# First version of a raw-engine DLRM tower: embedding gather, 496 bilinear pair interactions in split float32r, strip sums and a three-layer MLP, with hand-written semaphores

A Trainium2 kernel in raw Bass, reviewed for correctness before it was run.

## The reference

~~~python
import numpy as np
import jax
import jax.numpy as jnp
def _softmax(x, axis=-1):
    return jax.nn.softmax(x, axis=axis)
def _gelu(x):
    return jax.nn.gelu(x, approximate=True)
def _silu(x):
    return jax.nn.silu(x)
def _sigmoid(x):
    return jax.nn.sigmoid(x)
def _layernorm(x, axis=-1, eps=1e-05):
    m = jnp.mean(x, axis=axis, keepdims=True)
    v = jnp.var(x, axis=axis, keepdims=True)
    return (x - m) / jnp.sqrt(v + eps)
def _scatter_add(tgt, idx, src, axis=0):
    return tgt.at[idx].add(src)
def _segment_sum(src, seg, n):
    return jax.ops.segment_sum(src, seg, n)
kernel_name = 'mk_dlrm_tower_d1_rec_r8_18a944'
def setup_inputs(seed: int=0):
    np.random.seed(seed)
    _w = jnp.asarray
    def _rec_inputs():
        import jax
        import jax.numpy as jnp
        _tk = jax.random.key(seed)
        dense_ctx = jax.random.normal(jax.random.fold_in(_tk, 190), (512, 16), jnp.float32)
        ids = jnp.stack([jax.random.randint(jax.random.fold_in(_tk, 200 + f), (512,), 0, v, jnp.int32) for f, v in enumerate([1250, 12500, 1250, 1250, 1000, 1250, 12500, 1000, 1000, 12500, 12500, 125000, 125000, 125000, 12500, 1250, 1000, 1250, 1250, 1250, 12500, 12500, 1250, 1250, 1250, 1000, 1250, 1250, 1250, 1000, 1250, 1000])], axis=1)
        tbl_0 = 0.05 * jax.random.normal(jax.random.fold_in(_tk, 500 + 0), (1250, 64), jnp.float32)
        tbl_1 = 0.05 * jax.random.normal(jax.random.fold_in(_tk, 500 + 1), (12500, 64), jnp.float32)
        tbl_2 = 0.05 * jax.random.normal(jax.random.fold_in(_tk, 500 + 2), (1250, 64), jnp.float32)
        tbl_3 = 0.05 * jax.random.normal(jax.random.fold_in(_tk, 500 + 3), (1250, 64), jnp.float32)
        tbl_4 = 0.05 * jax.random.normal(jax.random.fold_in(_tk, 500 + 4), (1000, 64), jnp.float32)
        tbl_5 = 0.05 * jax.random.normal(jax.random.fold_in(_tk, 500 + 5), (1250, 64), jnp.float32)
        tbl_6 = 0.05 * jax.random.normal(jax.random.fold_in(_tk, 500 + 6), (12500, 64), jnp.float32)
        tbl_7 = 0.05 * jax.random.normal(jax.random.fold_in(_tk, 500 + 7), (1000, 64), jnp.float32)
        tbl_8 = 0.05 * jax.random.normal(jax.random.fold_in(_tk, 500 + 8), (1000, 64), jnp.float32)
        tbl_9 = 0.05 * jax.random.normal(jax.random.fold_in(_tk, 500 + 9), (12500, 64), jnp.float32)
        tbl_10 = 0.05 * jax.random.normal(jax.random.fold_in(_tk, 500 + 10), (12500, 64), jnp.float32)
        tbl_11 = 0.05 * jax.random.normal(jax.random.fold_in(_tk, 500 + 11), (125000, 64), jnp.float32)
        tbl_12 = 0.05 * jax.random.normal(jax.random.fold_in(_tk, 500 + 12), (125000, 64), jnp.float32)
        tbl_13 = 0.05 * jax.random.normal(jax.random.fold_in(_tk, 500 + 13), (125000, 64), jnp.float32)
        tbl_14 = 0.05 * jax.random.normal(jax.random.fold_in(_tk, 500 + 14), (12500, 64), jnp.float32)
        tbl_15 = 0.05 * jax.random.normal(jax.random.fold_in(_tk, 500 + 15), (1250, 64), jnp.float32)
        tbl_16 = 0.05 * jax.random.normal(jax.random.fold_in(_tk, 500 + 16), (1000, 64), jnp.float32)
        tbl_17 = 0.05 * jax.random.normal(jax.random.fold_in(_tk, 500 + 17), (1250, 64), jnp.float32)
        tbl_18 = 0.05 * jax.random.normal(jax.random.fold_in(_tk, 500 + 18), (1250, 64), jnp.float32)
        tbl_19 = 0.05 * jax.random.normal(jax.random.fold_in(_tk, 500 + 19), (1250, 64), jnp.float32)
        tbl_20 = 0.05 * jax.random.normal(jax.random.fold_in(_tk, 500 + 20), (12500, 64), jnp.float32)
        tbl_21 = 0.05 * jax.random.normal(jax.random.fold_in(_tk, 500 + 21), (12500, 64), jnp.float32)
        tbl_22 = 0.05 * jax.random.normal(jax.random.fold_in(_tk, 500 + 22), (1250, 64), jnp.float32)
        tbl_23 = 0.05 * jax.random.normal(jax.random.fold_in(_tk, 500 + 23), (1250, 64), jnp.float32)
        tbl_24 = 0.05 * jax.random.normal(jax.random.fold_in(_tk, 500 + 24), (1250, 64), jnp.float32)
        tbl_25 = 0.05 * jax.random.normal(jax.random.fold_in(_tk, 500 + 25), (1000, 64), jnp.float32)
        tbl_26 = 0.05 * jax.random.normal(jax.random.fold_in(_tk, 500 + 26), (1250, 64), jnp.float32)
        tbl_27 = 0.05 * jax.random.normal(jax.random.fold_in(_tk, 500 + 27), (1250, 64), jnp.float32)
        tbl_28 = 0.05 * jax.random.normal(jax.random.fold_in(_tk, 500 + 28), (1250, 64), jnp.float32)
        tbl_29 = 0.05 * jax.random.normal(jax.random.fold_in(_tk, 500 + 29), (1000, 64), jnp.float32)
        tbl_30 = 0.05 * jax.random.normal(jax.random.fold_in(_tk, 500 + 30), (1250, 64), jnp.float32)
        tbl_31 = 0.05 * jax.random.normal(jax.random.fold_in(_tk, 500 + 31), (1000, 64), jnp.float32)
        _rk = jax.random.fold_in(_tk, 7)
        W_top1 = 0.0441942 * jax.random.normal(jax.random.fold_in(_tk, 801), (512, 512), jnp.float32)
        W_top2 = 0.0441942 * jax.random.normal(jax.random.fold_in(_tk, 802), (512, 256), jnp.float32)
        W_top3 = 0.0625 * jax.random.normal(jax.random.fold_in(_tk, 803), (256, 1), jnp.float32)
        b_top1 = jnp.zeros((512,), jnp.float32)
        b_top2 = jnp.zeros((256,), jnp.float32)
        return (dense_ctx, ids, tbl_0, tbl_1, tbl_2, tbl_3, tbl_4, tbl_5, tbl_6, tbl_7, tbl_8, tbl_9, tbl_10, tbl_11, tbl_12, tbl_13, tbl_14, tbl_15, tbl_16, tbl_17, tbl_18, tbl_19, tbl_20, tbl_21, tbl_22, tbl_23, tbl_24, tbl_25, tbl_26, tbl_27, tbl_28, tbl_29, tbl_30, tbl_31, W_top1, b_top1, W_top2, b_top2, W_top3)
    dense_ctx, ids, tbl_0, tbl_1, tbl_2, tbl_3, tbl_4, tbl_5, tbl_6, tbl_7, tbl_8, tbl_9, tbl_10, tbl_11, tbl_12, tbl_13, tbl_14, tbl_15, tbl_16, tbl_17, tbl_18, tbl_19, tbl_20, tbl_21, tbl_22, tbl_23, tbl_24, tbl_25, tbl_26, tbl_27, tbl_28, tbl_29, tbl_30, tbl_31, W_top1, b_top1, W_top2, b_top2, W_top3 = _rec_inputs()
    def _L0_rec_setup():
        import jax, jax.numpy as jnp
        import numpy as np
        BATCH = 1024
        NUM_FIELDS = 32
        EMBED_DIM = 64
        NUM_IX = NUM_FIELDS * (NUM_FIELDS - 1) // 2
        key = jax.random.key(seed)
        kx, kk = jax.random.split(key)
        x = jax.random.normal(kx, (BATCH, NUM_FIELDS, EMBED_DIM), dtype=jnp.float32)
        fan = EMBED_DIM + EMBED_DIM
        limit = float(np.sqrt(6.0 / fan))
        kernel = jax.random.uniform(kk, (EMBED_DIM, NUM_IX, EMBED_DIM), dtype=jnp.float32, minval=-limit, maxval=limit)
        return {'x': x, 'kernel': kernel}
    _L0_rec_all = _L0_rec_setup()
    _L0_rec_in = {k: v for k, v in _L0_rec_all.items() if k in ('kernel',)}
    del _L0_rec_all
    return {'dense_ctx': dense_ctx, 'ids': ids, 'tbl_0': tbl_0, 'tbl_1': tbl_1, 'tbl_2': tbl_2, 'tbl_3': tbl_3, 'tbl_4': tbl_4, 'tbl_5': tbl_5, 'tbl_6': tbl_6, 'tbl_7': tbl_7, 'tbl_8': tbl_8, 'tbl_9': tbl_9, 'tbl_10': tbl_10, 'tbl_11': tbl_11, 'tbl_12': tbl_12, 'tbl_13': tbl_13, 'tbl_14': tbl_14, 'tbl_15': tbl_15, 'tbl_16': tbl_16, 'tbl_17': tbl_17, 'tbl_18': tbl_18, 'tbl_19': tbl_19, 'tbl_20': tbl_20, 'tbl_21': tbl_21, 'tbl_22': tbl_22, 'tbl_23': tbl_23, 'tbl_24': tbl_24, 'tbl_25': tbl_25, 'tbl_26': tbl_26, 'tbl_27': tbl_27, 'tbl_28': tbl_28, 'tbl_29': tbl_29, 'tbl_30': tbl_30, 'tbl_31': tbl_31, 'W_top1': W_top1, 'b_top1': b_top1, 'W_top2': W_top2, 'b_top2': b_top2, 'W_top3': W_top3, 'L0_rec_kernel': _L0_rec_in['kernel']}
def reference(dense_ctx, ids, tbl_0, tbl_1, tbl_2, tbl_3, tbl_4, tbl_5, tbl_6, tbl_7, tbl_8, tbl_9, tbl_10, tbl_11, tbl_12, tbl_13, tbl_14, tbl_15, tbl_16, tbl_17, tbl_18, tbl_19, tbl_20, tbl_21, tbl_22, tbl_23, tbl_24, tbl_25, tbl_26, tbl_27, tbl_28, tbl_29, tbl_30, tbl_31, W_top1, b_top1, W_top2, b_top2, W_top3, L0_rec_kernel):
    import jax
    import jax.numpy as jnp
    def _L0_rec_ref(x, kernel):
        import jax, jax.numpy as jnp
        import numpy as np
        BATCH = 1024
        NUM_FIELDS = 32
        EMBED_DIM = 64
        NUM_IX = NUM_FIELDS * (NUM_FIELDS - 1) // 2
        num_fields = x.shape[1]
        row, col = np.triu_indices(num_fields, k=1)
        p = x[:, row]
        q = x[:, col]
        out = jnp.einsum('bni,oni,bno->bn', p, kernel, q)
        return out
    e = jnp.stack([tbl_0[ids[:, 0]], tbl_1[ids[:, 1]], tbl_2[ids[:, 2]], tbl_3[ids[:, 3]], tbl_4[ids[:, 4]], tbl_5[ids[:, 5]], tbl_6[ids[:, 6]], tbl_7[ids[:, 7]], tbl_8[ids[:, 8]], tbl_9[ids[:, 9]], tbl_10[ids[:, 10]], tbl_11[ids[:, 11]], tbl_12[ids[:, 12]], tbl_13[ids[:, 13]], tbl_14[ids[:, 14]], tbl_15[ids[:, 15]], tbl_16[ids[:, 16]], tbl_17[ids[:, 17]], tbl_18[ids[:, 18]], tbl_19[ids[:, 19]], tbl_20[ids[:, 20]], tbl_21[ids[:, 21]], tbl_22[ids[:, 22]], tbl_23[ids[:, 23]], tbl_24[ids[:, 24]], tbl_25[ids[:, 25]], tbl_26[ids[:, 26]], tbl_27[ids[:, 27]], tbl_28[ids[:, 28]], tbl_29[ids[:, 29]], tbl_30[ids[:, 30]], tbl_31[ids[:, 31]]], axis=1)
    z = _L0_rec_ref(e, L0_rec_kernel)
    z = z.reshape(z.shape[0], -1)
    h = jnp.concatenate([z, dense_ctx], axis=1)
    h = jnp.maximum(h @ W_top1 + b_top1, 0.0)
    h = jnp.maximum(h @ W_top2 + b_top2, 0.0)
    y = h @ W_top3
    return y
_drawn_inputs = setup_inputs
def setup_inputs(seed=0):
    import zlib
    import numpy as np
    out = dict(_drawn_inputs(seed))
    spreads = {'b_top1': (0.0, 0.1), 'b_top2': (0.0, 0.1)}
    factors = {}
    for name, (base, spread) in spreads.items():
        noise = np.random.default_rng([zlib.crc32(name.encode()), seed]).standard_normal(out[name].shape)
        drawn = base * np.exp(spread * noise) if base else spread * noise
        out[name] = jnp.asarray(drawn.astype(out[name].dtype))
    for name, factor in factors.items():
        out[name] = (out[name] * factor).astype(out[name].dtype)
    return out
~~~

## The kernel

A first version; none has passed the check yet.

The kernel gathers 32 embedding fields by indirect DMA. It transposes each field on TensorE and keeps a hi and a lo float32r half, so that two one-pass matmuls per block of two field pairs give nearly fp32 products. VectorE multiplies each result by the partner fields, and selector matmuls sum the products into four 32-row strips of one PSUM bank, already laid out as the contraction rows of the first MLP layer. Five engine programs run a common unit schedule over small rings, so that gathers, kernel splits, matmuls and products overlap.

~~~python
from contextlib import ExitStack
import numpy as np
import concourse.bass as bass
from concourse import mybir
from concourse.alu_op_type import AluOpType as ALU
F32, F32R, I32 = mybir.dt.float32, mybir.dt.float32r, mybir.dt.int32
ACT = mybir.ActivationFunctionType
P = 128
BATCH, FIELDS, EMBED = 512, 32, 64
DENSE, HID1, HID2 = 16, 512, 256
NB = BATCH // P
GROUPS = FIELDS // 2
PSUM_BANKS, BANK = 8, 512
BLOCKS = [(j, pair) for j in range(1, FIELDS) for pair in range((j + 1) // 2)]
NBLOCKS = len(BLOCKS)
UNIT = 2
UNITS = [(j, pair, min(UNIT, (j + 1) // 2 - pair)) for j in range(1, FIELDS)
         for pair in range(0, (j + 1) // 2, UNIT)]
NUNITS = len(UNITS)
FIRST_BLOCK = [sum(u[2] for u in UNITS[:k]) for k in range(NUNITS + 1)]
UNITS_THROUGH = [sum(u[0] <= j for u in UNITS) for j in range(FIELDS)]
CHUNK = 64
CHUNKS = NBLOCKS // CHUNK
STRIPS = 4
SEL_W = 62
K_GROUP = 16
K_GROUPS = NBLOCKS // K_GROUP
K_STAGES = 3
K_RING = 8
M_RING = 3
T_RING = 3
P_RING = 6
LAG = 2
EARLY = 10
def unit_of_block(t):
    return next(k for k in range(NUNITS) if FIRST_BLOCK[k + 1] > t)
OPERANDS_AFTER = {-1: [0, 1]}
for _f in range(2, FIELDS):
    _last = UNITS_THROUGH[_f - 1] - 1
    _first = UNITS_THROUGH[_f - 2]
    OPERANDS_AFTER.setdefault(_last if _f <= EARLY else (_first + _last) // 2, []).append(_f)
SPLIT_AFTER = {-1: [0, 1]}
for _g in range(2, K_GROUPS):
    _at = UNITS_THROUGH[_g - 1] - 1 if _g < K_RING else unit_of_block(K_GROUP * (_g - K_RING + 1) + 8)
    SPLIT_AFTER.setdefault(_at, []).append(_g)
def tower(nc, ids, tables, kernel_t, consts, w1, dense_t, b1, w2, b2, w3, y):
    ctx = ExitStack()
    with ctx:
        def sb(name, shape, dt=F32):
            return ctx.enter_context(nc.sbuf_tensor(name, shape, dt))
        def ps(name, shape):
            return ctx.enter_context(nc.psum_tensor(name, shape, F32))
        def sem(name):
            return ctx.enter_context(nc.semaphore(name))
        idx = sb("idx", [P, FIELDS * NB], I32)
        rows = sb("rows", [P, FIELDS, NB, EMBED])
        const = sb("const", [P, P + SEL_W])
        identity, selector = const[:, 0:P], const[:, P:P + SEL_W]
        rows_twice = sb("rows_twice", [P, 2, NB, 2, EMBED])
        e_pair = sb("e_pair", [P, GROUPS, BATCH])
        e_hi = sb("e_hi", [P, M_RING, BATCH], F32R)
        e_lo = sb("e_lo", [P, M_RING, BATCH], F32R)
        k_stage = sb("k_stage", [P, K_STAGES, K_GROUP // 2, P])
        k_split = sb("k_split", [P, K_RING * K_GROUP // 2, 2, P], F32R)
        prod = sb("prod", [P, P_RING, UNIT * BATCH])
        z_sb = sb("z_sb", [P, CHUNKS, BATCH])
        dense_sb = sb("dense_sb", [P, BATCH])
        w1_sb = sb("w1_sb", [P, CHUNKS + 1, HID1])
        w2_sb = sb("w2_sb", [P, HID1 // P, HID2])
        w3_sb = sb("w3_sb", [P, HID2 // P])
        b1_sb = sb("b1_sb", [P, HID1 // P])
        b2_sb = sb("b2_sb", [P, HID2 // P])
        h1_sb = rows[:, 0:8].rearrange("p (m f) t e -> p m (f t e)", m=4)
        h2_sb = rows[:, 8:12].rearrange("p (m f) t e -> p m (f t e)", m=2)
        y_sb = rows[0:1, 12:14].rearrange("p f t e -> p (f t e)")
        t_ps = ps("t_ps", [P, T_RING * UNIT, BANK])
        tr_ps = ps("tr_ps", [P, NB, P])
        z_ps = ps("z_ps", [P, BANK])
        ids_arrived = sem("ids_arrived")
        const_arrived = sem("const_arrived")
        weights_arrived = sem("weights_arrived")
        rows_arrived = [sem(f"rows_arrived_{f}") for f in range(FIELDS)]
        k_arrived = [sem(f"k_arrived_{s}") for s in range(K_STAGES)]
        k_hi_done = sem("k_hi_done")
        k_lo_done = sem("k_lo_done")
        doubled = sem("doubled")
        transposed = sem("transposed")
        e_hi_done = sem("e_hi_done")
        e_pair_done = sem("e_pair_done")
        e_lo_done = sem("e_lo_done")
        t_done = sem("t_done")
        prod_done = sem("prod_done")
        summed = sem("summed")
        z_done = sem("z_done")
        h1_ready, h1_act = sem("h1_ready"), sem("h1_act")
        h2_ready, h2_act = sem("h2_ready"), sem("h2_act")
        y_ready, y_done, y_stored = sem("y_ready"), sem("y_done"), sem("y_stored")
        block = ctx.enter_context(nc.Block())
        def halves(g):
            ring = (g % K_RING) * (K_GROUP // 2)
            at = slice(ring, ring + K_GROUP // 2)
            return g % K_STAGES, at, ((slice(0, 64), slice(64, 128), 0), (slice(64, 128), slice(0, 64), 1))
        def freed_units(g):
            return unit_of_block(K_GROUP * (g - K_RING + 1) - 1) + 1
        @block.sync
        def _(sp):
            sp.dma_start(idx[:], ids).then_inc(ids_arrived, 16)
            sp.dma_start(const[:], consts).then_inc(const_arrived, 16)
            for g in range(K_GROUPS):
                if g >= K_STAGES:
                    sp.wait_ge(k_lo_done, 2 * (g - K_STAGES + 1))
                n = K_GROUP // 2
                sp.dma_start(k_stage[:, g % K_STAGES], kernel_t[:, g * n:(g + 1) * n, :]).then_inc(
                    k_arrived[g % K_STAGES], 16)
                if g == K_STAGES:
                    for dst, src in ((w1_sb, w1), (w2_sb, w2), (w3_sb, w3), (b1_sb, b1), (b2_sb, b2),
                                     (dense_sb, dense_t)):
                        sp.dma_start(dst[:], src).then_inc(weights_arrived, 16)
            sp.wait_ge(y_done, 1)
            sp.dma_start(y, y_sb).then_inc(y_stored, 16)
            sp.wait_ge(y_stored, 16)
        @block.gpsimd
        def _(pool):
            pool.wait_ge(ids_arrived, 16)
            for f in range(FIELDS):
                for t in range(NB):
                    at = f * NB + t
                    nc.gpsimd.indirect_dma_start(
                        out=rows[:, f, t, :], out_offset=None, in_=tables[f],
                        in_offset=bass.IndirectOffsetOnAxis(ap=idx[:, at:at + 1], axis=0),
                    ).then_inc(rows_arrived[f], 16)
        @block.scalar
        def _(act):
            def operands(f):
                act.wait_ge(rows_arrived[f], 16 * NB)
                if f >= 2:
                    act.wait_ge(transposed, f - 1)
                nc.scalar.copy(rows_twice[:, f % 2],
                               rows[:, f].unsqueeze(2).broadcast_to([P, NB, 2, EMBED])).then_inc(doubled, 1)
                act.wait_ge(transposed, f + 1)
                half = slice(64 * (f % 2), 64 * (f % 2) + 64)
                nc.scalar.copy(e_pair[half, f // 2, :], tr_ps[half].rearrange("p t b -> p (t b)")).then_inc(
                    e_pair_done, 1)
                if f >= 1:
                    if f > M_RING:
                        act.wait_ge(t_done, UNITS_THROUGH[f - M_RING])
                    nc.scalar.copy(e_hi[:, f % M_RING, :], tr_ps[:].rearrange("p t b -> p (t b)")).then_inc(
                        e_hi_done, 1)
            def split(g):
                stage, at, parts = halves(g)
                act.wait_ge(k_arrived[stage], 16 * (g // K_STAGES + 1))
                if g >= K_RING:
                    act.wait_ge(t_done, freed_units(g))
                for here, _, col in parts:
                    nc.scalar.copy(k_split[here, at, col, :], k_stage[here, stage]).then_inc(k_hi_done, 1)
            for k in range(-1, NUNITS):
                for g in SPLIT_AFTER.get(k, ()):
                    split(g)
                for f in OPERANDS_AFTER.get(k, ()):
                    operands(f)
                done = FIRST_BLOCK[max(k - LAG, 0)] // CHUNK
                before = FIRST_BLOCK[max(k - 1 - LAG, 0)] // CHUNK
                for c in range(before, done):
                    act.wait_ge(summed, (c + 1) * CHUNK // STRIPS)
                    nc.scalar.copy(z_sb[:, c, :], z_ps[:]).then_inc(z_done, 1)
            act.wait_ge(summed, NBLOCKS // STRIPS)
            nc.scalar.copy(z_sb[:, CHUNKS - 1, :], z_ps[:]).then_inc(z_done, 1)
            act.wait_ge(weights_arrived, 16 * 6)
            for m in range(0, HID1 // P, 2):
                act.wait_ge(h1_ready, m + 1)
                nc.scalar.activation(h1_sb[:, m, :], t_ps[:, m, :], ACT.Relu, bias=b1_sb[:, m:m + 1]).then_inc(
                    h1_act, 1)
            act.wait_ge(h2_ready, 1)
            nc.scalar.activation(h2_sb[:, 0, :], t_ps[:, 4, :], ACT.Relu, bias=b2_sb[:, 0:1]).then_inc(h2_act, 1)
            act.wait_ge(y_ready, 1)
            nc.scalar.copy(y_sb, z_ps[0:1, :]).then_inc(y_done, 1)
        @block.vector
        def _(dve):
            def operands(f):
                if f >= 1:
                    dve.wait_ge(e_hi_done, f)
                    nc.vector.tensor_tensor(
                        e_lo[:, f % M_RING, :], tr_ps[:].rearrange("p t b -> p (t b)"),
                        e_hi[:, f % M_RING, :].bitcast(F32), ALU.subtract).then_inc(e_lo_done, 1)
            def split(g):
                stage, at, parts = halves(g)
                for n, (here, there, col) in enumerate(parts):
                    dve.wait_ge(k_hi_done, 2 * g + n + 1)
                    nc.vector.tensor_tensor(k_split[there, at, col, :], k_stage[here, stage],
                                            k_split[here, at, col, :].bitcast(F32),
                                            ALU.subtract).then_inc(k_lo_done, 1)
            for k in range(-1, NUNITS):
                if k >= 0:
                    j, pair, n = UNITS[k]
                    if pair + n == (j + 1) // 2 or pair == 0:
                        dve.wait_ge(e_pair_done, min(2 * (pair + n), j + 1))
                    if k >= P_RING:
                        dve.wait_ge(summed, -(-FIRST_BLOCK[k - P_RING + 1] // STRIPS))
                    dve.wait_ge(t_done, k + 1)
                    bank = UNIT * (k % T_RING)
                    nc.vector.tensor_tensor(
                        prod[:, k % P_RING, 0:n * BATCH], t_ps[:, bank:bank + n, :].rearrange("p n b -> p (n b)"),
                        e_pair[:, pair:pair + n, :].rearrange("p n b -> p (n b)"), ALU.mult).then_inc(prod_done, 1)
                for f in OPERANDS_AFTER.get(k, ()):
                    operands(f)
                for g in SPLIT_AFTER.get(k, ()):
                    split(g)
            dve.wait_ge(weights_arrived, 16 * 6)
            for m in range(1, HID1 // P, 2):
                dve.wait_ge(h1_ready, m + 1)
                nc.vector.tensor_scalar(h1_sb[:, m, :], t_ps[:, m, :], b1_sb[:, m:m + 1], 0.0, ALU.add,
                                        ALU.max).then_inc(h1_act, 1)
            dve.wait_ge(h2_ready, 2)
            nc.vector.tensor_scalar(h2_sb[:, 1, :], t_ps[:, 5, :], b2_sb[:, 1:2], 0.0, ALU.add,
                                    ALU.max).then_inc(h2_act, 1)
        @block.tensor
        def _(pe):
            def transpose(f):
                if f >= 1:
                    pe.wait_ge(e_pair_done, f)
                if f >= 2:
                    pe.wait_ge(e_lo_done, f - 1)
                pe.wait_ge(doubled, f + 1)
                for t in range(NB):
                    last = nc.tensor.transpose(tr_ps[:, t, :], rows_twice[:, f % 2, t].rearrange("p h e -> p (h e)"),
                                               identity)
                last.then_inc(transposed, 1)
            def sum_up(first):
                chunk, within = divmod(first, CHUNK)
                if chunk and not within:
                    pe.wait_ge(z_done, chunk)
                pe.wait_ge(prod_done, unit_of_block(first + STRIPS - 1) + 1)
                r = within // STRIPS
                for s in range(STRIPS):
                    k = unit_of_block(first + s)
                    col = (first + s - FIRST_BLOCK[k]) * BATCH
                    last = nc.tensor.matmul(
                        z_ps[32 * s:32 * s + 32, :], selector[:, SEL_W - 32 - 2 * r:SEL_W - 2 * r],
                        prod[:, k % P_RING, col:col + BATCH], start=(within == 0),
                        stop=(within == CHUNK - STRIPS))
                last.then_inc(summed, 1)
            pe.wait_ge(const_arrived, 16)
            sums = 0
            for k in range(-1, NUNITS):
                if k >= 0:
                    j, pair, n = UNITS[k]
                    if pair == 0:
                        pe.wait_ge(e_lo_done, j)
                    if k >= T_RING:
                        pe.wait_ge(prod_done, k - T_RING + 1)
                    for i in range(n):
                        t = FIRST_BLOCK[k] + i
                        if t % K_GROUP == 0:
                            pe.wait_ge(k_lo_done, 2 * (t // K_GROUP + 1))
                        tile = k_split[:, t // 2 % (K_RING * K_GROUP // 2), t % 2, :]
                        bank = t_ps[:, UNIT * (k % T_RING) + i, :]
                        nc.tensor.matmul(bank, tile, e_hi[:, j % M_RING, :], start=True, stop=False)
                        last = nc.tensor.matmul(bank, tile, e_lo[:, j % M_RING, :], start=False, stop=True)
                    last.then_inc(t_done, 1)
                for f in OPERANDS_AFTER.get(k, ()):
                    transpose(f)
                while sums + STRIPS <= FIRST_BLOCK[max(k - LAG + 1, 0)]:
                    sum_up(sums)
                    sums += STRIPS
            while sums < NBLOCKS:
                sum_up(sums)
                sums += STRIPS
            pe.wait_ge(weights_arrived, 16 * 6)
            pe.wait_ge(z_done, CHUNKS)
            for m in range(HID1 // P):
                cols = slice(m * P, (m + 1) * P)
                nc.tensor.matmul(t_ps[:, m, :], w1_sb[:, CHUNKS, cols], dense_sb[:], start=True, stop=False)
                for c in range(CHUNKS):
                    last = nc.tensor.matmul(t_ps[:, m, :], w1_sb[:, c, cols], z_sb[:, c, :], start=False,
                                            stop=(c == CHUNKS - 1))
                last.then_inc(h1_ready, 1)
            pe.wait_ge(h1_act, HID1 // P)
            for m in range(HID2 // P):
                for c in range(HID1 // P):
                    last = nc.tensor.matmul(t_ps[:, 4 + m, :], w2_sb[:, c, m * P:(m + 1) * P], h1_sb[:, c, :],
                                            start=(c == 0), stop=(c == HID1 // P - 1))
                last.then_inc(h2_ready, 1)
            pe.wait_ge(h2_act, HID2 // P)
            for c in range(HID2 // P):
                last = nc.tensor.matmul(z_ps[0:1, :], w3_sb[:, c:c + 1], h2_sb[:, c, :], start=(c == 0),
                                        stop=(c == HID2 // P - 1))
            last.then_inc(y_ready, 1)
def kernel(**inputs):
    import concourse.bacc as bacc
    from concourse.bass_utils import run_bass_kernel_spmd
    pair_index = {}
    for i in range(FIELDS):
        for j in range(i + 1, FIELDS):
            pair_index[i, j] = len(pair_index)
    ids = np.asarray(inputs["ids"]).reshape(NB, P, FIELDS).transpose(1, 2, 0).reshape(P, FIELDS * NB)
    k_in = np.asarray(inputs["L0_rec_kernel"])
    w1_in = np.asarray(inputs["W_top1"])
    k_t = np.zeros((P, NBLOCKS // 2, 2, EMBED), k_in.dtype)
    w1 = np.zeros((CHUNKS + 1, P, HID1), w1_in.dtype)
    for t, (j, pair) in enumerate(BLOCKS):
        for h in range(2):
            i = 2 * pair + h
            if i < j:
                n = pair_index[i, j]
                k_t[64 * (t % 2):64 * (t % 2) + 64, t // 2, h, :] = k_in[:, n, :]
                within = t % CHUNK
                w1[t // CHUNK, 32 * (within % STRIPS) + 2 * (within // STRIPS) + h] = w1_in[n]
    w1[CHUNKS, 0:DENSE] = w1_in[len(pair_index):]
    dense_in = np.asarray(inputs["dense_ctx"])
    dense_t = np.zeros((P, BATCH), dense_in.dtype)
    dense_t[0:DENSE] = dense_in.T
    consts = np.zeros((P, P + SEL_W), np.float32)
    consts[:, 0:P] = np.eye(P)
    consts[0:64, P + 30] = 1.0
    consts[64:128, P + 31] = 1.0
    arrays = {
        "ids": ids,
        **{f"table_{f}": np.asarray(inputs[f"tbl_{f}"]) for f in range(FIELDS)},
        "kernel_t": k_t.reshape(P, NBLOCKS // 2, 2 * EMBED),
        "consts": consts,
        "w1": w1.transpose(1, 0, 2),
        "dense_t": dense_t,
        "b1": np.asarray(inputs["b_top1"]).reshape(HID1 // P, P).T,
        "w2": np.asarray(inputs["W_top2"]).reshape(HID1 // P, P, HID2).transpose(1, 0, 2),
        "b2": np.asarray(inputs["b_top2"]).reshape(HID2 // P, P).T,
        "w3": np.asarray(inputs["W_top3"]).reshape(HID2 // P, P).T,
    }
    arrays = {n: np.ascontiguousarray(a) for n, a in arrays.items()}
    nc = bacc.Bacc("TRN2", target_bir_lowering=False, num_devices=1)
    ap = {n: nc.dram_tensor(n, a.shape, mybir.dt.from_np(a.dtype), kind="ExternalInput").ap()
          for n, a in arrays.items()}
    y = nc.dram_tensor("y", (1, BATCH), F32, kind="ExternalOutput").ap()
    tower(nc, ap["ids"], [ap[f"table_{f}"] for f in range(FIELDS)], ap["kernel_t"], ap["consts"], ap["w1"],
          ap["dense_t"], ap["b1"], ap["w2"], ap["b2"], ap["w3"], y)
    result = run_bass_kernel_spmd(nc, [arrays], core_ids=[0])
    return np.asarray(result.results[0]["y"]).reshape(BATCH, 1)
~~~

## The check

The check is the build for the chip, then a run in the instruction-level simulator with its race detector on. The run must end, and the outputs must be finite and agree with the reference within bounds. The ways it can end:

A. it passes
B. a data race: two accesses to the same memory (SBUF, PSUM or DRAM) that nothing orders, a PSUM bank conflict among them
C. a semaphore race: a wait that different increments can meet, or an increment or clear that is not ordered with a wait and can change what the wait sees
D. deadlock or hang: instructions wait on each other for ever, whether the build finds the cycle, the simulator stops, or the run times out
E. NaN or inf turns up in an output or on the way
F. wrong values: finite, but they differ from the reference by more than the check allows
G. a read of memory that was never written or still holds another tile's data, or an access out of bounds
H. the build refuses the kernel: no space, an operand or instruction that the hardware rules do not allow, or a check of the builder such as low-precision accumulation
I. the chip stops the program with an error

## The review, before the run

**Counts.** `BLOCKS` has 2·(1+…+15)+16 = 256 entries. That makes 136 units, 4 chunks and 16 kernel groups. PSUM is 6 + 1 + 1 = 8 banks. SBUF comes to about 210.2 KB per partition against about 212,800 bytes, which is tight but fits. About 56 semaphores are used.

**tr_ps.** PE writes it. ACT reads it for `e_pair` and `e_hi`, and DVE reads it for `e_lo`. The next transpose waits for `e_pair_done >= f` and `e_lo_done >= f-1`, and `e_lo` itself waits for `e_hi_done`. ACT and DVE therefore never read the bank at the same time.

**rows_twice.** The ring is two deep. Field f waits for `transposed >= f-1`, so transpose f-2 has finished.

**e_hi / e_lo, ring of 3.** ACT waits for `t_done >= UNITS_THROUGH[f - M_RING]` from f=4. Field 0 has no `e_hi`, so f=3 takes a fresh slot. DVE inherits the order through `e_hi_done`. DVE's older read of `e_hi` is covered because PE waits for `e_lo_done >= j` before the units of j.

**e_pair.** DVE waits only at the first and last unit of each j. A middle unit needs at most 2·((j+1)//2)−2 fields, and the last wait of j−1 already covered 2·(j//2). Example: at j=9 the middle unit reads fields 4..7, and j=8 waited for 8.

**t_ps and prod.** Unit k reuses its banks after `prod_done >= k-2`. A `prod` slot is reused after `ceil(FIRST_BLOCK[k-5]/4)` sums, which covers unit k−6 exactly. PE reaches those sums by iteration k−1 using products that DVE has already made, so there is no cycle.

**k_stage / k_split.** DMA g waits for `k_lo_done >= 2*(g-2)`, so both engines have read the stage. For g ≥ 8, ACT waits for `freed_units(g)`. For g=8 this is 10 units, and the split runs after unit 14. Hi and lo land on opposite halves, and t//2 % 64 matches the ring. ACT's hi write for column 1 may overlap in time with DVE's lo write for column 0. The bytes are interleaved but disjoint.

**z_ps.** ACT copies chunk c at the iteration where `FIRST_BLOCK[k-2]` reaches 64(c+1). PE first needs `z_done` at iteration k+1 or later. The loop copies chunks 0–2 and the tail copies chunk 3. Each strip is its own quadrant, so the four `start` flags clear separate zero regions, as the Trainium skill's PSUM page states.

**Semaphores with several producers.** `rows_arrived[f]` (64), `weights_arrived` (96) and `h1_act` (4) are waited for only at their full totals. Each `k_arrived[s]` has one DMA in flight.

**Aliases.** `h1_sb`, `h2_sb` and `y_sb` reuse `rows`. The ACT reads reach DVE through `doubled`, then PE, then `h1_ready`.

**Layout.** The kernel is indexed [o, n, i], and o is the contraction. The selector slice puts half h at row 2r+h, which matches the `w1` row 32·(within%4)+2·(within//4)+h. The dummy half (i=j) has zero kernel values and zero weights, but its `e_pair` data is written. The 496 pair rows and 16 dense rows make 512.

**Numerics.** (k_hi+k_lo)·(e_hi+e_lo) keeps nearly fp32 accuracy. The strip sums and MLP are plain fp32. float32r operands are written as float32r by ACT and DVE.

**Engine rules.** No DVE instruction has two PSUM inputs. The two SBUF inputs of `split` start on the same partition, and only the output moves to the other half. GpSimd and DMA never touch PSUM.

**Least trusted.** The output `z_ps[32 * s:32 * s + 32, :]` at s=3 starts at partition 96 with an fp32 operand and no explicit tile position. The Trainium skill's TensorE page lists 96 among the legal column starts, so the remaining doubt is whether the builder infers it. The SBUF margin of about 2.7 KB comes next.

Chances: A 0.72, B 0.05, C 0.02, D 0.03, E 0.01, F 0.04, G 0.02, H 0.10, I 0.01.

Forecast: A

## The result

The version passed the check.

## Why

One run is shown and it passed. No earlier try or run with a part left out is printed, so each slip below is worked from the code and not run.

**One transposition bank.** `tr_ps` is one bank, written by PE and read by ACT and DVE.
- ACT copies `e_pair` first and `e_hi` second. DVE starts `e_lo` only after `dve.wait_ge(e_hi_done, f)`.
- The next transpose waits for `pe.wait_ge(e_pair_done, f)` and `pe.wait_ge(e_lo_done, f - 1)`.
- With the two ACT copies swapped, `e_hi_done` would fire before the `e_pair` read. ACT and DVE would then read the bank with nothing between them.

**The accumulator bank.** `z_ps` is drained by ACT between chunks.
- `FIRST_BLOCK[36]` is 64, so ACT copies chunk 0 in its trip k=38, after `act.wait_ge(summed, (c + 1) * CHUNK // STRIPS)`.
- `FIRST_BLOCK[38]` is 68, so PE opens chunk 1 in its trip k=39, behind `pe.wait_ge(z_done, chunk)`.
- No operand step falls between these trips: f=17 comes at trip 37 and f=18 at trip 42. Without the `z_done` wait, a `start` matmul could overwrite sums not yet copied.
- The four strips start in four different quadrants, so one strip's `start` does not reset another's accumulation.

**The product ring.** DVE's unit 6 waits for `summed >= 1`, because `FIRST_BLOCK[1]` is 1.
- With `LAG = 2`, PE issues the first sum in trip 4, since `FIRST_BLOCK[3]` is 4. That is before unit 6.
- With `LAG = 8`, that sum would move to trip 10, at the end of PE's loop body.
- In PE's order, trip 9 comes earlier and waits for `prod_done >= 7`. In DVE's order, the wait for `summed >= 1` stands before the seventh product. PE's first sum would stand behind the wait for DVE's seventh product, and that product behind the wait for PE's first sum: a deadlock.

**The operand and kernel rings.** `e_hi` is rewritten after `act.wait_ge(t_done, UNITS_THROUGH[f - M_RING])`. This wait has a second support. ACT has already passed `act.wait_ge(transposed, f + 1)`, and PE issues that transpose after those units. For `k_split`, group 8 needs 10 finished units and is split after unit 14.

**Shared DMA semaphores.** `rows_arrived[f]` (64) and `weights_arrived` (96) are waited for only at their totals. Each `k_arrived` has one load in flight, because load g waits for `k_lo_done >= 2*(g-2)`.

**Layout and values.** Blocks number 256, which is 4 chunks of 64. The selector slice starts at 30−2r, so half h lands in row 2r+h, the same row the host gives `w1`. The unused half of an odd j has zero kernel columns and zero weight rows, and its `e_pair` data is written. Hi and lo kernel halves sit on opposite partition halves, and the transposed field stands on both. Two matmuls therefore add all four partial products.

**Space.** The SBUF tensors sum to 210,200 bytes against about 212,800.

**Not settled.** The error size is not printed, nor how float32r rounds. No run shows which waits are redundant.

## On a chip

The VectorE page of the Trainium skill warns that dense on-completion semaphore increments from several engines can deadlock on trn2. ACT, DVE and PE all post such increments here, and a simulator pass does not settle it. Nothing shown tells whether the simulator rounds float32r as the chip does.

## The review in hindsight

The forecast was right. What decided it was closing each ring with its own count: the `prod` slot against `ceil(FIRST_BLOCK[k-5]/4)`, the middle units of `e_pair` against the previous j's last wait, and `z_ps` against the trip in which PE next needs it.

The least trusted place, the strip at partition 96, was chosen sensibly and was cleared by the build and run.

Two steps were thinner than the rest. "keeps nearly fp32 accuracy" was asserted with no bound on float32r rounding; the pass supports the outcome but not that figure. The absence of a cycle was argued for `prod` and `z_ps`. It was not traced for the opposite order of work in ACT and DVE, where ACT splits before its operands and DVE does its operands before its splits. That order is safe: a split in ACT waits for the load of its group, which from group 3 on depends on DVE's split three groups earlier, in an earlier trip; from group 8 on it also waits for `t_done >= freed_units(g)`, which counts units that PE issues in earlier trips. The index layout of the gather was also left unmentioned; it holds, since column `f * NB + t` matches the host's transpose.

## What to carry to other kernels

For each ring in a hand-synchronised kernel, write down the trip in which the consumer frees a slot and the trip in which the producer needs it, using real numbers from the schedule tables. Check the lag of a delayed consumer against the ring depth: a lag longer than the ring can support turns a safe wait into a cycle. Where two engines read one PSUM bank, check that a semaphore separates the reads as well as the writes. Where several transfers in flight together share one DMA semaphore, wait for it only at their full total.
